# A change to a kernel

A Trainium2 kernel in raw Bass for eight cores. Each change is traced through the code before it is run; then its result is given, and at the end why.

## The inputs

From the reference program:

~~~python
kernel_name = 'mk_macaron_d1_jaxref_1024_d0da2c'
~~~

The reference program's inputs, by name, type and shape, before any split over the cores:

~~~text
L0_attn_hidden_states: float32 [8, 4096, 1024]
L0_attn_w_q: float32 [1024, 1024]
L0_attn_w_k: float32 [1024, 1024]
L0_attn_w_v: float32 [1024, 1024]
L0_attn_w_o: float32 [1024, 1024]
L0_attn_gate: float32 [1]
L0_attn_memory: float32 [1024, 1024]
L0_attn_memory_norm: float32 [1024]
L0_ffn_cn_w1: float32 [1024, 1024]
L0_ffn_cn_b1: float32 [1024]
L0_ffn_cn_w2: float32 [1024, 512]
L0_ffn_cn_b2: float32 [512]
L0_ffn_cn_w3: float32 [512, 256]
L0_ffn_cn_b3: float32 [256]
L0_ffn_cn_w4: float32 [256, 1]
L0_ffn_cn_b4: float32 [1]
L0_ffn_gc_w1: float32 [1024, 512]
L0_ffn_gc_b1: float32 [512]
L0_ffn_gc_w2: float32 [512, 256]
L0_ffn_gc_b2: float32 [256]
L0_ffn_gc_w3: float32 [256, 1]
L0_ffn_gc_b3: float32 [1]
L0_ffn_adaptive_range: float32 [1]
~~~

## The kernel

This version passes the check below. Parts that the changes do not touch are left out, as marked.

~~~python
import numpy as np
from contextlib import ExitStack
import concourse.bass as bass
import concourse.mybir as mybir
from concourse.bass_utils import run_bass_kernel_spmd
F32 = mybir.dt.float32
BF16 = mybir.dt.bfloat16
AF = mybir.ActivationFunctionType
ALU = mybir.AluOpType
AX = mybir.AxisListType
D = 1024
SEQ = 4096
DT = 8
T = 512
NB = SEQ // T
NTT = 4
# ... lines 17 to 32 left out
LAST = NB - 1
HT = T // 2
# ... lines 35 to 65 left out
class Signal:
# ... lines 67 to 71 left out
    def up(self, key, by=1):
        self.n += by
        self.counts[key] = self.n
        return self.sem, by
    def at(self, key):
        if self.final:
            return self.sem, self.counts[key]
        return self.sem, self.counts.get(key, 1)
    def now(self):
        return self.sem, self.n
class Banks:
# ... lines 83 to 86 left out
    def take(self, key):
        self.slots[key] = (self.n % 8, self.n // 8)
        self.n += 1
        return self.slots[key]
    def at(self, key):
        if self.final:
            return self.slots[key]
        return self.slots.get(key, (0, 0))
# ... lines 95 to 98 left out
def emit(plan, final):
# ... lines 100 to 117 left out
    xn1_d = nc.dram_tensor("xn1_d", [NB, T, D], BF16, kind="Internal").ap()
    xn2_d = nc.dram_tensor("xn2_d", [NB, T, D], BF16, kind="Internal").ap()
    xn3_d = nc.dram_tensor("xn3_d", [NB, T, D], BF16, kind="Internal").ap()
# ... lines 121 to 124 left out
    def sb(name, shape, dt, off=None):
        n = int(np.prod(shape[1:])) * (4 if dt == F32 else 2)
        if off is None:
            off = top[0]
            top[0] += -(-n // 32) * 32
        return nc.alloc_sbuf_tensor_at(name, shape, dt, offset=off), off
    w1, _ = sb("w1", [128, DT, D], BF16)
    w2, _ = sb("w2", [128, DT, 512], BF16)
    w3, _ = sb("w3", [128, 4, 256], BF16)
    w4r, _ = sb("w4r", [128, 2, 128], BF16)
    gw3r, _ = sb("gw3r", [128, 2, 128], BF16)
    wq_sb, xa = sb("wq_sb", [128, DT, D], BF16)
    wk_sb, _ = sb("wk_sb", [128, DT, D], BF16)
    wvo, _ = sb("wvo", [128, DT, D], BF16)
    wmo, xa3 = sb("wmo", [128, DT, D], BF16)
    x0_ring, _ = sb("x0_ring", [128, 8, D], F32, xa + 16384)
    wv_st, _ = sb("wv_st", [128, DT, D], BF16, xa)
    wo_st, _ = sb("wo_st", [128, DT, D], BF16, xa + 16384)
    mem_st, _ = sb("mem_st", [128, DT, D], BF16, xa)
    gw1a, _ = sb("gw1a", [128, DT, 512], BF16, xa)
    gw2a, _ = sb("gw2a", [128, 4, 256], BF16, xa + 8192)
    u_x, _ = sb("u_x", [128, DT, T], BF16, xa3)
    v_x, _ = sb("v_x", [128, DT, T], BF16, xa3 + 8192)
    gw1c, _ = sb("gw1c", [128, DT, 512], BF16, xa + 16384)
    gw2c, _ = sb("gw2c", [128, 4, 256], BF16, xa + 16384 + 8192)
    s_f, sf = sb("s_f", [128, DT, D], F32)
    s_bf, sbf = sb("s_bf", [128, DT, D], BF16)
    u_a, _ = sb("u_a", [128, 2, DT, T], BF16, sf)
    v_a, _ = sb("v_a", [128, 2, DT, T], BF16, sf + 16384)
    u_c, _ = sb("u_c", [128, 2, DT, T], BF16, sf)
    v_c, _ = sb("v_c", [128, 2, DT, T], BF16, sf + 16384)
    p1_a, _ = sb("p1_a", [128, DT, T], BF16, sbf)
    h1_a, _ = sb("h1_a", [128, DT, T], BF16, sbf + 8192)
    p1_c, _ = sb("p1_c", [128, DT, T], BF16, sbf)
    h1_c, _ = sb("h1_c", [128, DT, T], BF16, sbf + 8192)
    xt, _ = sb("xt", [128, 2, DT, T], BF16)
    xr, xro = sb("xr", [128, 4, D], F32)
    xtok, _ = sb("xtok", [128, NTT, D], BF16)
    xtok_b, _ = sb("xtok_b", [128, NTT, D], BF16, xro)
    r0 = top[0]
    top[0] += 40960
    ffn = {}
    for ph in "AC":
        ffn[ph] = dict(
# ... lines 169 to 171 left out
            ctr=sb("ctr_" + ph, [128, 12, 32], F32, r0 + 22528)[0],
            kt=sb("kt_" + ph, [128, 2, T], F32, r0 + 32768 if ph == "A" else xa + 8192)[0],
            xs=sb("xs_" + ph, [128, 4, T], BF16, r0 + 36864 if ph == "A" else xa + 12288)[0],
            cbf=sb("cbf_" + ph, [128, T], BF16, r0 + 30720)[0],
            th=sb("th_" + ph, [128, 3, T], F32, r0 + 24576)[0])
    tq_a, _ = sb("tq_a", [128, 2, D], F32, r0 + 8192)
    tq_7, _ = sb("tq_7", [128, NTT, D], F32, sf)
    xb0, _ = sb("xb0", [128, NTT, D], F32, sf + 16384)
    tq_c, _ = sb("tq_c", [128, NTT, D], F32, xa + 32768)
    ffn["A"].update(u=[u_a[:, 0], u_a[:, 1], u_x], v=[v_a[:, 0], v_a[:, 1], v_x], p1=p1_a, h1=h1_a)
# ... lines 182 to 188 stand in the diff
    sq, _ = sb("sq", [128, DT, T], BF16, r0 + 24576)
    a_t, _ = sb("a_t", [128, 1280], BF16, r0 + 32768)
    ebuf, _ = sb("ebuf", [128, 2, T], BF16, r0 + 36864)
    zmn, _ = sb("zmn", [128, DT, 2], BF16, r0 + 38912)
    A_OFF = [0, 512, 896, 1152]
    idb, _ = sb("idb", [128, 128], BF16)
    mask, _ = sb("mask", [128, T], BF16)
    onesz, _ = sb("onesz", [128, 128], BF16)
    pack, _ = sb("pack", [128, P_N], F32)
    ones32, _ = sb("ones32", [128, 128], F32, r0 + 24576)
    iota_a, _ = sb("iota_a", [128, 128], F32, r0 + 28672)
    iota_b, _ = sb("iota_b", [128, 128], F32, r0 + 29696)
    half, _ = sb("half", [128, 2], F32)
    misc, _ = sb("misc", [128, 16], F32)
    b4h, gb3h, kap, ar7 = (misc[:, i:i + 1] for i in range(4))
    tg, omg, gact, mnp = (misc[:, i:i + 1] for i in range(4, 8))
    c0 = {"A": misc[:, 8:9], "C": misc[:, 9:10]}
    gtan = {"A": misc[:, 10:11], "C": misc[:, 11:12]}
    gsig, actv = misc[:, 12:13], misc[:, 13:14]
    bnq, _ = sb("bnq", [128, 2, NTT, 4, 6], F32)
    mv, _ = sb("mv", [128, 2, NTT, 2], F32)
    st_r, _ = sb("st_r", [128, 32], F32)
    st_nm, _ = sb("st_nm", [128, 32], F32)
    st_nmr, _ = sb("st_nmr", [128, 32], F32)
    st_hr, _ = sb("st_hr", [128, 32], F32)
    st_ir, _ = sb("st_ir", [128, 32], F32, r0 + 24064)
    st_q, _ = sb("st_q", [128, 32], F32, r0 + 24192)
    st_mup, _ = sb("st_mup", [128, 32], F32, r0 + 24320)
    tmp, _ = sb("tmp", [128, 12, 4], F32)
    qsum, _ = sb("qsum", [128, NTT, 4], F32)
    ck, _ = sb("ck", [128, 3, NTT], F32, r0 + 24448)
    tk, _ = sb("tk", [128, 2, 8, NTT], F32)
    rlm, _ = sb("rlm", [128, 2, 2, NTT], F32, r0 + 35840)
    macc, _ = sb("macc", [128, DT, NB], F32)
    msum, _ = sb("msum", [128, DT], F32, r0 + 31744)
    m_bf, _ = sb("m_bf", [128, DT], BF16, r0 + 31776)
    h1g, _ = sb("h1g", [128, 4], BF16, r0 + 31808)
    h2g, _ = sb("h2g", [128, 2], BF16, r0 + 31840)
    zacc, _ = sb("zacc", [128, DT], F32, r0 + 35904)
    zf, _ = sb("zf", [128, DT], F32, r0 + 35936)
    assert top[0] <= 229344, top[0]
    ps = nc.alloc_psum_tensor("ps", [128, 8, 512], F32)
    def sem(name):
        return st.enter_context(nc.semaphore(name))
    def sig(name):
        return Signal(sem(name), plan.setdefault(name, {}), final)
    bank_full = [sem(f"bank_full{i}") for i in range(8)]
    bank_free = [sem(f"bank_free{i}") for i in range(8)]
    banks = Banks(plan.setdefault("banks", {}), final)
    const_ld = sig("const_ld")
# ... lines 239 to 244 stand in the diff
    xn1_st = [sig(f"xn1_st{i}") for i in range(8)]
    xn2_st = [sig(f"xn2_st{i}") for i in range(4)]
    xn3_st = [sig(f"xn3_st{i}") for i in range(4)]
# ... lines 248 to 255 left out
    pool_seq = sig("pool_seq")
# ... lines 257 to 270 left out
    ctr_ok = sig("ctr_ok")
    tok_ok = sig("tok_ok")
    norm_ok = sig("norm_ok")
    x_ok = sig("x_ok")
# ... lines 275 to 281 left out
    zmn_ok = sig("zmn_ok")
    sbf_ok = sig("sbf_ok")
    lin_ok = sig("lin_ok")
# ... lines 285 to 290 stand in the diff
        return tq_7[:, tt, :] if b == NB - 1 else tq_a[:, tt % 2, :]
    def uv_buffers(ph, b):
        return ffn[ph]["u"][SLOT[ph][b]], ffn[ph]["v"][SLOT[ph][b]]
# ... lines 294 to 297 left out
    def xr_item(ph, tile):
        return "ABC".index(ph) * 32 + tile
    def half_of(x, h):
        return x[..., h * HT:(h + 1) * HT]
# ... lines 302 to 304 left out
        bk, use = banks.at(key)
        return bank_full[bk], use + 1
    def freed_at(key):
        bk, use = banks.at(key)
        return bank_free[bk], use + 1
    def tensor_program(te):
        def take(key):
            bk, use = banks.take(key)
            if use:
                te.wait_ge(bank_free[bk], use)
            return bk
# ... lines 316 to 352 left out
        def layer2(ph, b, k):
            bks = [take(("L2", ph, b, k, et)) for et in range(4)]
            if ph == "A" and b == 0 and k == 0:
                te.wait_ge(*w2_ld.at("w2"))
# ... lines 357 to 405 left out
        def fold_group(which, g):
            src = wv_st if which == "v" else mem_st
# ... lines 408 to 538 left out
        def last_layer3(k, h):
            bks = [take(("L3", "C", LAST, k, et, h)) for et in range(2)]
            for kt, et in L3_STEPS:
                if et == 0:
                    te.wait_ge(*freed_at(("L2", "C", LAST, k, kt, h)))
                i = te.matmul(out=ps[:, bks[et], 0:HT], lhsT=w3[:, kt, et * 128:(et + 1) * 128],
                              rhs=half_of(ffn["C"]["h2"][:, kt, :], h), start=(kt == 0),
# ... lines 546 to 557 stand in the diff
                te.wait_ge(*freed_at(("L3", "C", LAST, k, kt, h)))
                i = te.matmul(out=ps[:, bk, 0:HT], lhsT=w4r[:, kt, :],
                              rhs=half_of(ffn["C"]["h3"][:, kt, :], h),
                              start=(kt == 0), stop=(kt == 1))
            i.then_inc(bank_full[bk], 1)
        def last_cycles():
            behind = None
# ... lines 565 to 579 stand in the diff
        bk = take(("ACTIVE",))
        te.wait_ge(*misc_ok.at("mn"))
        te.matmul(out=ps[:, bk, 0:1], lhsT=ones32[:, :], rhs=mnp,
                  start=True, stop=True).then_inc(bank_full[bk], 1)
# ... lines 584 to 650 left out
    def scalar_program(s):
        def normalize(ph, b, tt):
            i = 4 * b + tt
            if ph == "A" and b > 0:
                s.wait_ge(*xn2_st[tt].at(b - 1))
            elif ph == "A":
                s.wait_ge(*xn1_st[tt].at(4 * (NB - 2) + tt))
                s.wait_ge(*full_at(("M", "P", NB - 2)))
            elif ph == "B":
                s.wait_ge(*(xn3_st[tt].at(b - 1) if b > 0 else xn2_st[tt].at(NB - 1)))
                if b > 0 and tt == 0:
                    s.wait_ge(*full_at(("M", "B", b - 1)))
            elif b >= 2:
                s.wait_ge(*full_at(("M", "P", b - 2)))
                if b >= 4:
                    s.wait_ge(*xn1_st[i % 8].at(i - 8))
            if ph == "P":
                s.wait_ge(*x0_ld[i % 8].at(i))
                s.wait_ge(*stat_ok.at(i // 2))
                src, scale, bias = x0_ring[:, i % 8, :], st_r[:, i:i + 1], st_nmr[:, i:i + 1]
            elif ph == "A":
                s.wait_ge(*norm_ok.at(b))
                s.wait_ge(*x_ok.at((ph, i)))
                src, scale, bias = (xr[:, tt, :], tk[:, b % 2, 5, tt:tt + 1],
                                    tk[:, b % 2, 6, tt:tt + 1])
            else:
                s.wait_ge(*nrm_ok.at((b, tt)))
                src, scale, bias = xr[:, tt, :], st_r[:, i:i + 1], st_nmr[:, i:i + 1]
            s.activation(out=xtok_tile(ph, b, tt), in_=src, func=AF.Identity, scale=scale,
                         bias=bias).then_inc(*xn_ok.up((ph, b, tt)))
# ... lines 681 to 699 left out
        def spread(ph, b, tt):
            x, t, sc = xr[:, tt, :], spread_buffer(ph, b, tt), tk[:, b % 2]
            s.wait_ge(*tok_ok.at((ph, b)))
            s.wait_ge(*xr_ld[tt].at(xr_item(ph, 4 * b + tt)))
            if ph == "A" and b < NB - 1:
                if 4 * b + tt >= 2:
                    s.wait_ge(*x_ok.at((ph, 4 * b + tt - 2)))
            elif ph == "C" and b > 0:
                s.wait_ge(*x_ok.at((ph, 4 * b + tt - 4)))
            for q, src, m, a in ((0, 2, 1, 3), (1, 3, 2, 4), (2, 0, 2, 4), (3, 1, 1, 3)):
                i = s.activation(out=t[:, q * 256:(q + 1) * 256],
                                 in_=x[:, src * 256:(src + 1) * 256], func=AF.Identity,
                                 scale=sc[:, m, tt:tt + 1], bias=sc[:, a, tt:tt + 1])
            i.then_inc(*tq_ok.up((ph, b, tt)))
        def gelu1(ph, b, k, p):
            if k == 0:
                s.wait_ge(*freed_at(("UV", ph, b, 3 * (2 * p + 1) + 1)))
                src = pair(uv_buffers(ph, b)[0], p)
            else:
                s.wait_ge(*pre_ok.at((ph, b, k, p)))
                src = pair(ffn[ph]["p1"], p)
# ... lines 721 to 724 left out
        def gelu2(ph, b, k):
            for et in range(4):
                bk, use = banks.at(("L2", ph, b, k, et))
                s.wait_ge(bank_full[bk], use + 1)
                s.activation(out=ffn[ph]["h2"][:, et, :], in_=ps[:, bk, :], func=AF.Gelu,
                             bias=pack[:, P_B2 + et:P_B2 + et + 1]).then_inc(bank_free[bk], 1)
        def gelu3(ph, b, k):
            for et in range(2):
                bk, use = banks.at(("L3", ph, b, k, et))
                s.wait_ge(bank_full[bk], use + 1)
                s.activation(out=ffn[ph]["h3"][:, et, :], in_=ps[:, bk, :], func=AF.Gelu,
                             bias=pack[:, P_B3 + et:P_B3 + et + 1]).then_inc(bank_free[bk], 1)
        def tanh4(ph, b, k):
            if b > 0 and k == 0:
                s.wait_ge(*ctr_ok.at((ph, b - 1)))
            bk, use = banks.at(("L4", ph, b, k))
            s.wait_ge(bank_full[bk], use + 1)
            s.activation(out=ffn[ph]["th"][:, k, :], in_=ps[:, bk, :], func=AF.Tanh, scale=0.5,
                         bias=b4h).then_inc(bank_free[bk], 1)
        def gnet(ph, layer):
            bk, use = banks.at(("G", ph, layer))
            s.wait_ge(bank_full[bk], use + 1)
            if layer == 1:
                for et in range(4):
                    i = s.activation(out=h1g[:, et:et + 1], in_=ps[:, bk, et:et + 1], func=AF.Gelu,
                                     bias=pack[:, P_GB1 + et:P_GB1 + et + 1])
            elif layer == 2:
                for et in range(2):
                    i = s.activation(out=h2g[:, et:et + 1], in_=ps[:, bk, et:et + 1], func=AF.Gelu,
                                     bias=pack[:, P_GB2 + et:P_GB2 + et + 1])
            else:
                i = s.activation(out=gtan[ph], in_=ps[:, bk, 0:1], func=AF.Tanh, scale=0.5,
                                 bias=gb3h)
            i.then_inc(bank_free[bk], 1)
        def fold_group(which, g):
# ... lines 760 to 764 left out
            s.activation(out=dst[:, g // 2, 0:T], in_=ps[:, bk, :],
                         func=AF.Copy).then_inc(bank_free[bk], 1)
        def value_group(b, g):
            bk, use = banks.at(("VO", b, g))
            s.wait_ge(bank_full[bk], use + 1)
            s.activation(out=v_sb[:, g // 2, (g % 2) * T:(g % 2 + 1) * T], in_=ps[:, bk, :],
                         func=AF.Copy).then_inc(bank_free[bk], 1)
        def filler(ph, b, k, place, first=0, last=None):
            for kind, which, g in fillers(ph, b, k, place)[first:last]:
                if kind == "UV":
                    k_group(ph, which, g)
                elif kind == "F":
# ... lines 777 to 779 left out
        def cycle(ph, b, k):
            if k > 0:
                early = 2 if AHEAD[ph][b] is not None else 0
                filler(ph, b, k - 1, 2, 0, early)
# ... lines 784 to 799 stand in the diff
            gelu3(ph, b, k)
            filler(ph, b, k, 1)
# ... lines 802 to 813 stand in the diff
                         in_=half_of(pair(ffn["C"]["p1"], p), h),
                         func=AF.Gelu).then_inc(*h1_ok.up(("C", LAST, k, p, h)))
        def last_gelu2(k, h, et):
            bk, use = banks.at(("L2", "C", LAST, k, et, h))
            s.wait_ge(bank_full[bk], use + 1)
            s.activation(out=half_of(ffn["C"]["h2"][:, et, :], h), in_=ps[:, bk, 0:HT], func=AF.Gelu,
                         bias=pack[:, P_B2 + et:P_B2 + et + 1]).then_inc(bank_free[bk], 1)
        def last_gelu3(k, h):
            for et in range(2):
                bk, use = banks.at(("L3", "C", LAST, k, et, h))
                s.wait_ge(bank_full[bk], use + 1)
                s.activation(out=half_of(ffn["C"]["h3"][:, et, :], h), in_=ps[:, bk, 0:HT],
                             func=AF.Gelu,
                             bias=pack[:, P_B3 + et:P_B3 + et + 1]).then_inc(bank_free[bk], 1)
        def last_tanh(k, h):
            if k == 0 and h == 0:
                s.wait_ge(*ctr_ok.at(("C", LAST - 1)))
            bk, use = banks.at(("L4", "C", LAST, k, h))
            s.wait_ge(bank_full[bk], use + 1)
            s.activation(out=half_of(ffn["C"]["th"][:, k, :], h), in_=ps[:, bk, 0:HT], func=AF.Tanh,
                         scale=0.5, bias=b4h).then_inc(bank_free[bk], 1)
        def last_cycles():
            for k in range(3):
# ... lines 837 to 863 stand in the diff
            if n >= 2:
                s.wait_ge(*freed_at(qk_key(n - 2)))
# ... lines 866 to 877 left out
        s.activation(out=tg, in_=pack[:, P_GATE:P_GATE + 1], func=AF.Tanh,
                     scale=0.5).then_inc(*gate_ok.up("gate"))
        for tt in range(NTT):
# ... lines 881 to 898 left out
        for tt in range(1, NTT):
            normalize("P", NB - 1, tt)
# ... lines 901 to 904 left out
        gnet("A", 3)
        for b in range(NB):
# ... lines 907 to 912 stand in the diff
            for which in QK_ORDER[b]:
                for et in range(DT):
                    elu(b, which, et)
                    if b == 0 and which == "k":
                        if et % 2 == 1:
                            spread("A", NB - 1, et // 2)
                    elif b > 0 and which == "k":
# ... lines 920 to 952 left out
    def vector_program(v):
        def step(i):
            i.then_inc(*dve_seq.up(dve_seq.n))
            v.wait_ge(*dve_seq.now())
        def statistics(ph, b, tt):
# ... lines 958 to 961 left out
            if ph == "P":
                v.wait_ge(*x0_ld[(4 * b + tt) % 8].at(4 * b + tt))
                src = x0_ring[:, (4 * b + tt) % 8, :]
            else:
                v.wait_ge(*freed_at(("PL", b, tt, 1)))
                src = xr[:, tt, :]
# ... lines 968 to 972 left out
        def transposed(b):
            for bk2 in range(2, 4):
                bk, use = banks.at(("T", "P", b, bk2))
                v.wait_ge(bank_full[bk], use + 1)
                v.tensor_copy(out=pair(xt[:, b], bk2),
                              in_=ps[:, bk, :].bitcast(BF16).rearrange("p (a t) -> p a t", a=2)
                              ).then_inc(bank_free[bk], 1)
        def uv_group(ph, b, g):
# ... lines 981 to 987 left out
            if which == 1:
                v.scalar_tensor_tensor(out=u[:, et, :], in0=ps[:, bk, :],
                                       scalar=pack[:, P_B1 + et:P_B1 + et + 1],
                                       in1=ffn[ph]["kt"][:, et % 2, :], op0=ALU.add,
                                       op1=ALU.add).then_inc(bank_free[bk], 1)
            else:
                v.tensor_tensor(out=vv[:, et, :], in0=ffn[ph]["kt"][:, et % 2, :],
                                in1=ps[:, bk, :], op=ALU.subtract).then_inc(bank_free[bk], 1)
# ... lines 996 to 1009 left out
        def prepare_w1(ph):
# ... lines 1011 to 1025 left out
            v.tensor_tensor(out=w1[:, 2:4, :], in0=w1[:, 2:4, :], in1=w1[:, 6:8, :],
                            op=ALU.subtract).then_inc(*w1n_ok.up(ph))
        def token_sums(ph, b):
            bk, use = banks.at(("M", ph, b))
            v.wait_ge(bank_full[bk], use + 1)
            v.tensor_copy(out=macc[:, :, b], in_=ps[:, bk, 0:DT]).then_inc(bank_free[bk], 1)
# ... lines 1032 to 1041 left out
        def token_couplings(ph, b):
            v.wait_ge(*freed_at(("L4", ph, b, 2)))
            if b > 0:
                v.wait_ge(*tok_ok.at((ph, b - 1)))
# ... lines 1046 to 1050 left out
            i.then_inc(*ctr_ok.up((ph, b)))
        def coupled(ph, b, k):
# ... lines 1053 to 1055 left out
            v.wait_ge(*freed_at(("L4", ph, b, k - 1)))
# ... lines 1057 to 1085 left out
        def combine(ph, b, tt):
            x = xr[:, tt, :]
            v.wait_ge(*tq_ok.at((ph, b, tt)))
            v.scalar_tensor_tensor(out=x, in0=x, scalar=tk[:, b % 2, 0, tt:tt + 1],
                                   in1=spread_buffer(ph, b, tt), op0=ALU.mult,
                                   op1=ALU.add).then_inc(*x_ok.up((ph, 4 * b + tt)))
        def fold_group(which, g):
# ... lines 1093 to 1097 left out
            v.tensor_copy(out=dst[:, g // 2, T:D], in_=ps[:, bk, :]).then_inc(bank_free[bk], 1)
        def filler(ph, b, k, place):
            for n, (kind, which, g) in enumerate(fillers(ph, b, k, place)):
                if kind == "UV" and not (place == 2 and n < 2):
                    uv_group(ph, which, g)
                elif kind == "F":
                    fold_group(which, g)
        def cycle(ph, b, k):
# ... lines 1106 to 1111 stand in the diff
                filler(ph, b, k - 1, 2)
                if b > 0:
# ... lines 1114 to 1121 stand in the diff
                feature_sums(ph, AHEAD[ph][b + 1])
        def last_coupled(k, h):
            u, vv = uv_buffers("C", LAST)
            p1 = ffn["C"]["p1"]
            c = half_of(ffn["C"]["cbf"], h)
            cb = c.unsqueeze(1).broadcast_to([128, 2, HT])
            v.wait_ge(*freed_at(("L4", "C", LAST, k - 1, h)))
            step(v.tensor_scalar(out=c, in0=half_of(ffn["C"]["th"][:, k - 1, :], h),
                                 scalar1=kap, scalar2=c0["C"], op0=ALU.mult, op1=ALU.add))
            term = p1 if k == 1 else u
            for op, p in COUPLED:
                if op == "mult":
                    i = v.tensor_tensor(out=half_of(pair(term, p), h), in0=half_of(pair(vv, p), h),
                                        in1=cb, op=ALU.mult)
                    i.then_inc(*mul_ok.up(("C", LAST, k, p, h)))
                else:
                    v.wait_ge(*mul_ok.at(("C", LAST, k, p, h)))
                    i = v.tensor_tensor(out=half_of(pair(p1, p), h), in0=half_of(pair(p1, p), h),
                                        in1=half_of(pair(u, p), h), op=ALU.add)
                    i.then_inc(*pre_ok.up(("C", LAST, k, p, h)))
        def last_turn(h):
            u, vv = uv_buffers("C", LAST)
            c = half_of(ffn["C"]["cbf"], h).unsqueeze(1).broadcast_to([128, 2, HT])
            for p in range(5):
                if p < 4:
                    i = v.tensor_tensor(out=half_of(pair(u, p), h), in0=half_of(pair(u, p), h), in1=c,
                                        op=ALU.mult)
                    i.then_inc(*turn_ok.up(("C", LAST, p, h)))
                if p > 0:
                    v.wait_ge(*turn_ok.at(("C", LAST, p - 1, h)))
                    i = v.tensor_tensor(out=half_of(pair(vv, p - 1), h),
# ... lines 1153 to 1179 stand in the diff
                                    in0=x[:, src * 256:(src + 1) * 256],
                                    scalar1=sc[:, m, tt:tt + 1], scalar2=sc[:, a, tt:tt + 1],
                                    op0=ALU.mult, op1=ALU.add)
            return i
        def combine_tile(x, t, sc, tt):
            return v.scalar_tensor_tensor(out=x, in0=x, scalar=sc[:, 0, tt:tt + 1], in1=t,
# ... lines 1186 to 1228 stand in the diff
            v.wait_ge(*e_ok.at(n))
            step(v.tensor_scalar(out=ebuf[:, n % 2, :], in0=ebuf[:, n % 2, :], scalar1=1.0,
                                 scalar2=None, op0=ALU.min))
            if which == "q":
                v.scalar_tensor_tensor(out=sq[:, et, :], in0=ps[:, bk, :], scalar=1.0,
                                       in1=ebuf[:, n % 2, :], op0=ALU.add,
                                       op1=ALU.max).then_inc(bank_free[bk], 1)
            else:
                if et == 0:
                    v.wait_ge(*(sk_st.at(b - 1) if b else norm_ok.at(NB - 1)))
                v.scalar_tensor_tensor(out=sk[:, et, :], in0=ps[:, bk, :], scalar=1.0,
                                       in1=ebuf[:, n % 2, :], op0=ALU.add, op1=ALU.max,
                                       accum_out=zacc[:, et:et + 1]).then_inc(bank_free[bk], 1)
        def state(b):
            for g in range(16):
# ... lines 1244 to 1252 left out
                i.then_inc(bank_free[bk], 1)
        def attention(b):
# ... lines 1255 to 1267 left out
            for jt in range(NTT):
# ... lines 1269 to 1271 left out
                v.tensor_tensor(out=a_t[:, A_OFF[jt]:A_OFF[jt] + n], in0=ps[:, bk, 0:n],
                                in1=mask[:, 0:n], op=ALU.mult).then_inc(bank_free[bk], 1)
# ... lines 1274 to 1279 left out
            v.tensor_scalar(out=rlm[:, 0, :, :],
                            in0=ps[:, bk, 0:2 * NTT].rearrange("p (t c) -> p c t", c=2),
                            scalar1=EPS, scalar2=None, op0=ALU.max).then_inc(bank_free[bk], 1)
            v.wait_ge(bank_free[bk], use + 1)
# ... lines 1284 to 1296 left out
            for tt in range(NTT):
                if b == 0:
                    v.wait_ge(*xb0_ld[tt].at("ld"))
                    v.wait_ge(*xr_st[tt].at(xr_item("A", 4 * (NB - 1) + tt)))
                    v.wait_ge(*xn_ok.at(("A", NB - 1, tt)))
                else:
                    v.wait_ge(*xr_ld[tt].at(xr_item("B", 4 * b + tt)))
                for eh in range(2):
# ... lines 1305 to 1308 left out
                    v.scalar_tensor_tensor(out=x, in0=ps[:, bk, :], scalar=rlm[:, 0, 1, tt:tt + 1],
                                           in1=x0, op0=ALU.mult, op1=ALU.add).then_inc(bank_free[bk], 1)
                    v.wait_ge(bank_free[bk], use + 1)
                    bk, use = banks.at(("PL", b, tt, eh))
                    v.wait_ge(bank_full[bk], use + 1)
                    v.scalar_tensor_tensor(out=x, in0=ps[:, bk, :], scalar=rlm[:, 0, 0, tt:tt + 1],
                                           in1=x, op0=ALU.mult, op1=ALU.add).then_inc(bank_free[bk], 1)
                statistics("B", b, tt)
            if b == 0:
                v.wait_ge(*x_ok.at(("A", 4 * NB - 1)))
# ... lines 1319 to 1340 left out
        bk, use = banks.at(("ACTIVE",))
        v.wait_ge(bank_full[bk], use + 1)
        v.tensor_scalar(out=actv, in0=ps[:, bk, 0:1], scalar1=EPS, scalar2=None,
                        op0=ALU.is_ge).then_inc(bank_free[bk], 1)
        v.wait_ge(bank_free[bk], use + 1)
        v.tensor_tensor(out=gact, in0=gsig, in1=actv, op=ALU.mult).then_inc(*misc_ok.up("misc"))
        v.wait_ge(*misc_ok.at("misc"))
        for tt in range(NTT):
# ... lines 1349 to 1373 left out
        for b in range(NB):
            for k in range(3):
# ... lines 1376 to 1381 stand in the diff
        for g in range(NG):
            uv_group("C", 0, g)
# ... lines 1384 to 1392 left out
    def gpsimd_program(g):
        def step(i):
            i.then_inc(*pool_seq.up(pool_seq.n))
            g.wait_ge(*pool_seq.now())
        def tt_(o, a, b, op):
            step(g.tensor_tensor(out=o, in0=a, in1=b, op=op))
        def ts_(o, a, s1, s2, op0, op1=None):
            if op1 is None:
                step(g.tensor_scalar(out=o, in0=a, scalar1=s1, scalar2=None, op0=op0))
            else:
                step(g.tensor_scalar(out=o, in0=a, scalar1=s1, scalar2=s2, op0=op0, op1=op1))
# ... lines 1404 to 1444 left out
        def couplings(ph, b):
# ... lines 1446 to 1448 left out
            g.wait_ge(*ctr_ok.at((ph, b)))
            g.wait_ge(*c0_ok.at(ph))
            if b > 1:
                g.wait_ge(*x_ok.at((ph, 4 * (b - 2) + 3)))
# ... lines 1453 to 1471 left out
            g.tensor_tensor(out=o[4], in0=t[7], in1=t[8],
                            op=ALU.subtract).then_inc(*tok_ok.up((ph, b)))
            if ph == "A":
                g.wait_ge(*tok_ok.at((ph, b)))
# ... lines 1476 to 1480 left out
                tt_(t[2], t[2], t[4], ALU.add)
                tt_(t[2], t[2], st_q[:, c], ALU.mult)
                tt_(t[4], t[1], st_mup[:, c], ALU.mult)
                tt_(t[6], t[4], t[4], ALU.mult)
                tt_(t[2], t[2], t[6], ALU.subtract)
                ts_(t[2], t[2], LN_EPS, None, ALU.add)
                tt_(o[5], t[2], half[:, 0:1].broadcast_to([128, 4]), ALU.pow)
# ... lines 1488 to 1526 stand in the diff
            g.wait_ge(*(freed_at(("PL", b, tt, 1)) if ph == "B" else x_ok.at((ph, i))))
            g.dma_start(out=dst[i * 128:(i + 1) * 128, :],
                        in_=xr[:, tt, :]).then_inc(*xr_st[tt].up(xr_item(ph, i), 16))
        def store_normalized(ph, b, tt):
            dst, signal = (xn2_d, xn2_st[tt]) if ph == "A" else (xn3_d, xn3_st[tt])
            g.wait_ge(*xn_ok.at((ph, b, tt)))
            g.dma_start(out=dst[b, tt * 128:(tt + 1) * 128, :],
                        in_=xtok[:, tt, :]).then_inc(*signal.up(b, 16))
        def load(dst, src, n, step, signal, key):
            for t in range(0, n, step):
                g.dma_start(out=dst[:, t:t + step, :],
                            in_=src[:, t:t + step, :]).then_inc(*signal.up(key, 16))
# ... lines 1539 to 1558 left out
        load(wo_st, woT, DT, 4, wv_ld, "ld")
        g.wait_ge(*freed_at(("G", "A", 2)))
        load(wv_st, wv, DT, 4, wv_ld, "ld")
# ... lines 1562 to 1570 stand in the diff
                load(mem_st, memT, DT, 4, mem_ld, "ld")
            if b == FOLD_M + 1:
                g.wait_ge(*freed_at(("F", "m", 14)))
                g.wait_ge(*freed_at(("F", "m", 15)))
                load(wq_sb, wqT, DT, 4, wqk_ld[0], "ld")
# ... lines 1576 to 1585 stand in the diff
            store_normalized("A", NB - 1, tt)
        for b in range(NB):
# ... lines 1588 to 1591 left out
            for tt in range(NTT):
                tile_statistics(b, tt)
                store_tile("B", b, tt)
                if tt > 0:
                    store_normalized("B", b, tt - 1)
            store_normalized("B", b, NTT - 1)
# ... lines 1598 to 1615 stand in the diff
            for tt in range(NTT):
                i = 4 * b + tt
                n = xr_item(ph, i)
# ... lines 1619 to 1622 left out
                if n >= 4:
                    q.wait_ge(*xr_st[tt].at(n - 4))
# ... lines 1625 to 1627 left out
                q.dma_start(out=xr[:, tt, :],
                            in_=src[i * 128:(i + 1) * 128, :]).then_inc(*xr_ld[tt].up(n, 16))
        def load_first():
            q.wait_ge(*mul_ok.at(("A", NB - 1, 2, 3)))
            for tt in range(NTT):
                q.wait_ge(*xr_st[tt].at(xr_item("A", tt)))
                q.dma_start(out=xb0[:, tt, :],
                            in_=x1_d[tt * 128:(tt + 1) * 128, :]).then_inc(*xb0_ld[tt].up("ld", 16))
        def load_last():
            q.wait_ge(*full_at(("PL", LAST, NTT - 1, 1)))
            for tt in range(NTT):
                i = 4 * LAST + tt
                q.wait_ge(*xr_st[tt].at(xr_item("B", i)))
                q.dma_start(out=xr_7[:, tt, :],
                            in_=x2_d[i * 128:(i + 1) * 128, :]).then_inc(*xr_7_ld[tt].up("ld", 16))
        def load_xt(ph, b):
            src = {"A": xn1_d, "B": xn2_d, "C": xn3_d}[ph]
# ... lines 1645 to 1660 left out
        def transpose_sk(b):
# ... lines 1662 to 1666 left out
                q.wait_ge(*full_at(("S", b - 1, 15)))
            else:
# ... lines 1669 to 1674 stand in the diff
            q.dma_start(out=xn1_d[i // 4, i % 4 * 128:(i % 4 + 1) * 128, :],
                        in_=xtok_tile("P", i // 4, i % 4)).then_inc(*xn1_st[i % 8].up(i, 16))
# ... lines 1677 to 1691 left out
        load_tiles("A", 0)
# ... lines 1693 to 1696 left out
            load_tiles("A", b)
# ... lines 1698 to 1709 left out
        load_tiles("C", 0)
        load_xt("C", 2)
        for b in range(1, NB):
            if b + 2 < NB:
                load_xt("C", b + 2)
# ... lines 1715 to 1720 stand in the diff
        blk.vector(vector_program)
        blk.gpsimd(gpsimd_program)
# ... lines 1723 to 1765 left out
~~~

## The check

Each version is built for the chip and then run in the instruction-level simulator with its race detector on. The run must end, and the outputs must be finite and agree with the reference within bounds. A version can fail by a data race, a semaphore race, a deadlock, NaN or inf, wrong values, a read of memory that it has not written, or a refusal by the build. The simulator fills memory that was never written with NaN and refuses most reads of bytes that still belong to an earlier tile. The race detector takes semaphore waits and drains, with what follows from them, as order. Queue order serves between TensorE's matmuls and transposes, except in the row-tile case below; on another engine it does not order a compute instruction's write after an earlier compute instruction's read, whatever the distance. It also counts as data races, when nothing orders them, two engines on one PSUM bank and 32-partition quadrant, reads included; two matmuls from different row tiles of one tiling mode into one bank and quadrant; and two Pool instructions in which different Q7 cores both read or both write the same 16 partitions, the cores being counted from each operand's start partition. A wait on an engine's compute instruction covers its earlier compute instructions. Most reads of SBUF or PSUM bytes last written under another tensor's name are refused, padding included.

## Change 1, to the kernel above

~~~diff
--- before.py
+++ after.py
@@ -182,7 +182,7 @@
     ffn["C"].update(u=[u_c[:, 0], u_c[:, 1]], v=[v_c[:, 0], v_c[:, 1]], p1=p1_c, h1=h1_c)
     xr_7, _ = sb("xr_7", [128, NTT, D], F32, xa3)
     tq_7c, _ = sb("tq_7c", [128, NTT, D], F32, r0)
-    lin, _ = sb("lin", [128, 2, 5, NTT], F32, r0 + 24064)
+    lin, _ = sb("lin", [128, 2, 2, NTT], F32, r0 + 24064)
     v_sb, _ = sb("v_sb", [128, NTT, D], BF16, r0)
     skt, _ = sb("skt", [128, NTT, D], BF16, r0 + 8192)
     sk, _ = sb("sk", [128, DT, T], BF16, r0 + 16384)
@@ -239,6 +239,7 @@
     x0_ld = [sig(f"x0_ld{i}") for i in range(8)]
     xr_ld = [sig(f"xr_ld{i}") for i in range(4)]
     xb0_ld = [sig(f"xb0_ld{i}") for i in range(4)]
+    last_st = sig("last_st")
     xr_7_ld = [sig(f"xr_7_ld{i}") for i in range(4)]
     xr_st = [sig(f"xr_st{i}") for i in range(4)]
     xt_ld = [sig(f"xt_ld{i}") for i in range(2)]
@@ -285,6 +286,7 @@
     tkl_ok = sig("tkl_ok")
     tql_ok = sig("tql_ok")
     tqa_ok = sig("tqa_ok")
+    tqp_ok = sig("tqp_ok")
     def spread_buffer(ph, b, tt):
         if ph == "C":
             return tq_c[:, tt, :]
@@ -546,12 +548,6 @@
                               stop=(kt == 3))
                 if kt == 3:
                     i.then_inc(bank_full[bks[et]], 1)
-        def keep_clock(key, n):
-            bk = take(key)
-            for _ in range(n):
-                i = te.matmul(out=ps[:, bk, 0:HT], lhsT=w2[:, 0, 0:128], rhs=w2[:, 0, 0:HT],
-                              start=True, stop=True)
-            i.then_inc(bank_free[bk], 1)
         def last_layer4(k, h):
             bk = take(("L4", "C", LAST, k, h))
             for kt in range(2):
@@ -565,15 +561,13 @@
             for k in range(3):
                 for h in range(2):
                     bks = []
+                    if behind is not None:
+                        last_layer3(*behind)
                     last_layer2(k, h, bks, [(kt, et) for kt in range(2) for et in range(4)])
                     if behind is not None:
-                        last_layer3(*behind)
+                        last_layer4(*behind)
                     last_layer2(k, h, bks, [(kt, et) for kt in range(2, 5) for et in range(4)])
-                    if behind is not None:
-                        last_layer4(*behind)
                     last_layer2(k, h, bks, [(kt, et) for et in range(4) for kt in range(5, DT)])
-                    if behind is not None:
-                        keep_clock(("W", k, h), 8)
                     behind = k, h
             last_layer3(*behind)
             last_layer4(*behind)
@@ -784,16 +778,12 @@
                 for p in range(4):
                     gelu1(ph, b, k, p)
                 filler(ph, b, k - 1, 2, early)
-            if b > 0 and k == 1:
-                spread(ph, b - 1, 1)
-                if ph == "A":
-                    normalize("A", b - 1, 0)
-            if b > 0 and k == 2 and ph == "A":
-                normalize("A", b - 1, 1)
-            if ph == "A" and b > 1 and k == 0:
-                normalize("A", b - 2, 3)
             gelu2(ph, b, k)
             filler(ph, b, k, 0)
+            if ph == "A" and b > 1 and k < 2:
+                normalize("A", b - 2, 2 + k)
+            if ph == "A" and b > 0 and k == 2:
+                normalize("A", b - 1, 0)
             if k == 2 and b + 1 < NB:
                 for p in range(3):
                     gelu1(ph, b + 1, 0, p)
@@ -802,12 +792,12 @@
             if k == 2 and b + 1 < NB:
                 gelu1(ph, b + 1, 0, 3)
             tanh4(ph, b, k)
-            if b > 0 and k < 2:
-                spread(ph, b - 1, 2 * k)
+            if b > 0:
+                spread(ph, b - 1, k)
             if b > 0 and k == 2:
                 spread(ph, b - 1, 3)
                 if ph == "A":
-                    normalize("A", b - 1, 2)
+                    normalize("A", b - 1, 1)
         def last_gelu1(k, h, p):
             s.wait_ge(*pre_ok.at(("C", LAST, k, p, h)))
             s.activation(out=half_of(pair(ffn["C"]["h1"], p), h),
@@ -837,27 +827,26 @@
                 for h in range(2):
                     nxt = (k, 1) if h == 0 else (k + 1, 0)
                     first = nxt[0] == 0 or nxt[0] == 3
-                    last_gelu2(k, h, 0)
-                    last_gelu2(k, h, 1)
+                    for et in range(4):
+                        last_gelu2(k, h, et)
                     if not first:
                         last_gelu1(*nxt, 0)
-                    last_gelu2(k, h, 2)
+                    last_gelu3(k, h)
                     if not first:
                         last_gelu1(*nxt, 1)
-                    last_gelu2(k, h, 3)
+                    last_tanh(k, h)
                     if not first:
                         last_gelu1(*nxt, 2)
                         last_gelu1(*nxt, 3)
-                    last_gelu3(k, h)
-                    last_tanh(k, h)
-            s.wait_ge(*tkl_ok.at(1))
-            s.wait_ge(*xr_7_ld[2].at("ld"))
-            sc = tk[:, LAST % 2]
-            for q, src, m, a in ((0, 2, 1, 3), (1, 3, 2, 4), (2, 0, 2, 4), (3, 1, 1, 3)):
-                i = s.activation(out=tq_7c[:, 2, q * 256:(q + 1) * 256],
-                                 in_=xr_7[:, 2, src * 256:(src + 1) * 256], func=AF.Identity,
-                                 scale=sc[:, m, 2:3], bias=sc[:, a, 2:3])
-            i.then_inc(*tqa_ok.up(2))
+            for tt in (0, 2):
+                s.wait_ge(*tkl_ok.at(tt // 2))
+                s.wait_ge(*xr_7_ld[tt].at("ld"))
+                sc = tk[:, LAST % 2]
+                for q, src, m, a in ((0, 2, 1, 3), (1, 3, 2, 4), (2, 0, 2, 4), (3, 1, 1, 3)):
+                    i = s.activation(out=tq_7c[:, tt, q * 256:(q + 1) * 256],
+                                     in_=xr_7[:, tt, src * 256:(src + 1) * 256], func=AF.Identity,
+                                     scale=sc[:, m, tt:tt + 1], bias=sc[:, a, tt:tt + 1])
+                i.then_inc(*tqa_ok.up(tt))
         def elu(b, which, et):
             n = qk_index(which, b, et)
             bk, use = banks.at(("QK", which, b, et))
@@ -907,6 +896,7 @@
             for k in range(3):
                 if b > 0 or k > 0:
                     cycle("A", b, k)
+        normalize("A", NB - 2, 2)
         normalize("A", NB - 2, 3)
         nc.scalar.preload_act_table_set("exp_and_others")
         for b in range(NB):
@@ -1106,6 +1096,7 @@
             if k == 0 and b > 0:
                 token_couplings(ph, b - 1)
                 if b > 1:
+                    combine(ph, b - 2, 2)
                     combine(ph, b - 2, 3)
             if k > 0:
                 coupled(ph, b, k)
@@ -1114,8 +1105,6 @@
                     combine(ph, b - 1, k - 1)
                 if k == 1:
                     turn(ph, b)
-                elif b > 0:
-                    combine(ph, b - 1, 2)
             filler(ph, b, k, 0)
             filler(ph, b, k, 1)
             if k == 2 and b + 1 < NB and AHEAD[ph][b + 1] is not None:
@@ -1153,27 +1142,33 @@
                                         in0=half_of(pair(vv, p - 1), h),
                                         in1=half_of(pair(u, p - 1), h), op=ALU.subtract)
             step(i)
-        def last_columns(k, h):
-            v.wait_ge(*freed_at(("L4", "C", LAST, k, h)))
-            if k == 0 and h == 0:
-                v.wait_ge(*tok_ok.at(("C", LAST - 1)))
-            row = half_of(ffn["C"]["th"][:, k, :], h)
-            n = 4 * k + 2 * h
+        def last_columns(k, h=None):
+            row, n = ffn["C"]["th"][:, 0:2, :].rearrange("p k t -> p (k t)"), slice(0, 8)
+            if k == 2:
+                row, n = half_of(ffn["C"]["th"][:, 2, :], h), slice(8 + 2 * h, 10 + 2 * h)
+                v.wait_ge(*freed_at(("L4", "C", LAST, 2, h)))
             for q in range(4):
-                i = v.transpose(out=ffn["C"]["ctr"][32 * q:32 * q + 32, n:n + 2, :],
+                i = v.transpose(out=ffn["C"]["ctr"][32 * q:32 * q + 32, n, :],
                                 in_=row[32 * q:32 * q + 32, :].rearrange(
                                     "p (a t) -> p a t", t=128)[:, :, 32 * q:32 * q + 32])
             i.then_inc(*ctr_ok.up(("C", LAST, k, h)))
         def last_scalars(h):
-            n = 8 + 2 * h
-            o = tk[:, LAST % 2, 0:5, 2 * h:2 * h + 2]
-            th = ffn["C"]["ctr"][:, n:n + 2, 0].unsqueeze(1).broadcast_to([128, 5, 2])
+            c = slice(2 * h, 2 * h + 2)
+            o = tk[:, LAST % 2]
+            th = ffn["C"]["ctr"][:, 8 + 2 * h:10 + 2 * h, 0].unsqueeze(1).broadcast_to([128, 2, 2])
+            nm = st_nm[:, 4 * LAST + 2 * h:4 * LAST + 2 * h + 2].unsqueeze(1).broadcast_to([128, 2, 2])
             v.wait_ge(*ctr_ok.at(("C", LAST, 2, h)))
             v.wait_ge(*lin_ok.at("lin"))
             v.wait_ge(*x_ok.at(("C", 4 * LAST - 5)))
-            step(v.tensor_tensor(out=o, in0=lin[:, 1, :, 2 * h:2 * h + 2], in1=th, op=ALU.mult))
-            v.tensor_tensor(out=o, in0=o, in1=lin[:, 0, :, 2 * h:2 * h + 2],
-                            op=ALU.add).then_inc(*tkl_ok.up(h))
+            step(v.tensor_tensor(out=o[:, 0:2, c], in0=lin[:, 1, 0:2, c], in1=th, op=ALU.mult))
+            step(v.tensor_tensor(out=o[:, 0:2, c], in0=o[:, 0:2, c], in1=lin[:, 0, 0:2, c], op=ALU.add))
+            v.tensor_tensor(out=o[:, 3, c], in0=o[:, 0, c], in1=o[:, 1, c], op=ALU.add)
+            v.tensor_tensor(out=o[:, 4, c], in0=o[:, 0, c], in1=o[:, 1, c], op=ALU.subtract)
+            step(v.tensor_scalar(out=o[:, 2, c], in0=o[:, 1, c], scalar1=-1.0, scalar2=None,
+                                 op0=ALU.mult))
+            v.tensor_tensor(out=o[:, 3:5, c], in0=o[:, 3:5, c], in1=nm, op=ALU.mult)
+            v.tensor_scalar(out=o[:, 0, c], in0=o[:, 0, c], scalar1=1.0, scalar2=None,
+                            op0=ALU.add).then_inc(*tkl_ok.up(h))
         def spread_tile(x, t, sc, tt):
             for q, src, m, a in ((0, 2, 1, 3), (1, 3, 2, 4), (2, 0, 2, 4), (3, 1, 1, 3)):
                 i = v.tensor_scalar(out=t[:, q * 256:(q + 1) * 256],
@@ -1186,43 +1181,42 @@
                                           op0=ALU.mult, op1=ALU.add)
         def last_but_one(tt):
             n = 4 * (LAST - 1) + tt
-            v.wait_ge(*tok_ok.at(("C", LAST - 1)))
-            v.wait_ge(*xr_ld[tt].at(xr_item("C", n)))
-            sc = tk[:, (LAST - 1) % 2]
-            step(spread_tile(xr[:, tt, :], tq_c[:, tt, :], sc, tt))
-            combine_tile(xr[:, tt, :], tq_c[:, tt, :], sc, tt).then_inc(*x_ok.up(("C", n)))
+            v.wait_ge(*tqp_ok.at(tt))
+            combine_tile(xr[:, tt, :], tq_c[:, tt, :], tk[:, (LAST - 1) % 2],
+                         tt).then_inc(*x_ok.up(("C", n)))
         def last_spread(tt):
             v.wait_ge(*tkl_ok.at(tt // 2))
             v.wait_ge(*xr_7_ld[tt].at("ld"))
             spread_tile(xr_7[:, tt, :], tq_7c[:, tt, :], tk[:, LAST % 2], tt).then_inc(*tql_ok.up(tt))
         def last_combine(tt):
-            v.wait_ge(*(tqa_ok if tt == 2 else tql_ok).at(tt))
+            v.wait_ge(*(tqa_ok if tt % 2 == 0 else tql_ok).at(tt))
             combine_tile(xr_7[:, tt, :], tq_7c[:, tt, :], tk[:, LAST % 2],
                          tt).then_inc(*x_ok.up(("C", 4 * LAST + tt)))
         def last_cycles():
             token_couplings("C", LAST - 1)
+            combine("C", LAST - 2, 2)
             combine("C", LAST - 2, 3)
-            for h in range(2):
-                last_coupled(1, h)
-                last_turn(h)
-                last_columns(0, h)
+            last_coupled(1, 0)
+            last_turn(0)
+            last_coupled(1, 1)
+            last_turn(1)
+            last_coupled(2, 0)
+            last_coupled(2, 1)
+            last_columns(1)
             last_but_one(0)
-            last_coupled(2, 0)
-            last_columns(1, 0)
-            last_coupled(2, 1)
-            last_columns(1, 1)
-            for tt in range(1, NTT):
-                last_but_one(tt)
+            last_but_one(1)
             last_columns(2, 0)
             last_scalars(0)
-            for tt in range(2):
-                last_spread(tt)
-                last_combine(tt)
+            last_spread(1)
+            last_combine(1)
+            last_combine(0)
             last_columns(2, 1)
             last_scalars(1)
             last_spread(3)
             last_combine(3)
             last_combine(2)
+            last_but_one(2)
+            last_but_one(3)
         def elu(b, which, et):
             n = qk_index(which, b, et)
             bk, use = banks.at(("QK", which, b, et))
@@ -1376,6 +1370,7 @@
                 if b > 0 or k > 0:
                     cycle("A", b, k)
         token_couplings("A", NB - 1)
+        combine("A", NB - 2, 2)
         combine("A", NB - 2, 3)
         for b in range(NB):
             attention(b)
@@ -1488,39 +1483,36 @@
                 tt_(t[4], st_nm[:, c], t[4], ALU.subtract)
                 g.tensor_tensor(out=o[6], in0=t[4], in1=o[5],
                                 op=ALU.mult).then_inc(*norm_ok.up(b))
+        def pool_spread(tt):
+            b = LAST - 1
+            x, t, sc = xr[:, tt, :], tq_c[:, tt, :], tk[:, b % 2]
+            g.wait_ge(*tok_ok.at(("C", b)))
+            g.wait_ge(*xr_ld[tt].at(xr_item("C", 4 * b + tt)))
+            g.wait_ge(*x_ok.at(("C", 4 * b + tt - 4)))
+            for q, src, m, a in ((0, 2, 1, 3), (1, 3, 2, 4), (2, 0, 2, 4), (3, 1, 1, 3)):
+                i = g.tensor_scalar(out=t[:, q * 256:(q + 1) * 256],
+                                    in0=x[:, src * 256:(src + 1) * 256],
+                                    scalar1=sc[:, m, tt:tt + 1], scalar2=sc[:, a, tt:tt + 1],
+                                    op0=ALU.mult, op1=ALU.add)
+            i.then_inc(*tqp_ok.up(tt))
         def last_couplings():
             n = slice(4 * LAST, 4 * LAST + 4)
-            hr, nm = (x[:, n].unsqueeze(1).broadcast_to([128, 2, NTT]) for x in (st_hr, st_nm))
+            hr = st_hr[:, n].unsqueeze(1).broadcast_to([128, 2, NTT])
             base, slope = lin[:, 0], lin[:, 1]
             t = tmp
-            g.wait_ge(*ctr_ok.at(("C", LAST, 1, 1)))
+            g.wait_ge(*ctr_ok.at(("C", LAST, 1, None)))
             ts_(ck[:, 0:2, :], ffn["C"]["ctr"][:, 0:8, 0].rearrange("p (k t) -> p k t", k=2),
                 kap, c0["C"], ALU.mult, ALU.add)
             tt_(t[:, 0, :], ck[:, 0, :], ck[:, 1, :], ALU.mult)
             ts_(t[:, 0, :], t[:, 0, :], -1.0, 1.0, ALU.mult, ALU.add)
             tt_(t[:, 1, :], ck[:, 0, :], ck[:, 1, :], ALU.add)
             tt_(t[:, 2:4, :], t[:, 0:2, :], hr, ALU.mult)
-            ts_(t[:, 4:6, :], t[:, 2:4, :], -1.0, None, ALU.mult)
-            tt_(t[:, 6, :], t[:, 2, :], t[:, 3, :], ALU.add)
-            tt_(t[:, 7, :], t[:, 2, :], t[:, 3, :], ALU.subtract)
-            tt_(base[:, 3:5, :], t[:, 6:8, :], nm, ALU.mult)
-            ts_(base[:, 0, :], t[:, 2, :], 1.0, None, ALU.add)
-            ts_(base[:, 1, :], t[:, 3, :], 0.0, None, ALU.add)
-            ts_(base[:, 2, :], t[:, 5, :], 0.0, None, ALU.add)
-            ts_(slope[:, 0, :], t[:, 5, :], 0.0, None, ALU.add)
+            ts_(slope[:, 0, :], t[:, 3, :], -1.0, None, ALU.mult)
             ts_(slope[:, 1, :], t[:, 2, :], 0.0, None, ALU.add)
-            ts_(slope[:, 2, :], t[:, 4, :], 0.0, None, ALU.add)
-            ts_(slope[:, 3, :], base[:, 4, :], 0.0, None, ALU.add)
-            ts_(slope[:, 4, :], base[:, 3, :], -1.0, None, ALU.mult)
-            ts_(t[:, 0:5, :], slope[:, :, :], c0["C"], None, ALU.mult)
-            tt_(base[:, :, :], base[:, :, :], t[:, 0:5, :], ALU.add)
+            ts_(t[:, 4:6, :], slope[:, :, :], c0["C"], None, ALU.mult)
+            tt_(base[:, :, :], t[:, 2:4, :], t[:, 4:6, :], ALU.add)
             g.tensor_scalar(out=slope[:, :, :], in0=slope[:, :, :], scalar1=kap, scalar2=None,
                             op0=ALU.mult).then_inc(*lin_ok.up("lin"))
-        def store_last(tt):
-            i = 4 * LAST + tt
-            g.wait_ge(*x_ok.at(("C", i)))
-            g.dma_start(out=out[i * 128:(i + 1) * 128, :],
-                        in_=xr_7[:, tt, :]).then_inc(*xr_st[tt].up(xr_item("C", i), 16))
         def store_tile(ph, b, tt):
             dst = {"A": x1_d, "B": x2_d, "C": out}[ph]
             i = 4 * b + tt
@@ -1562,9 +1554,10 @@
         for b in range(1, NB + 1):
             couplings("A", b - 1)
             if b > 1:
-                store_normalized("A", b - 2, 2)
-                store_tile("A", b - 2, 3)
-                store_normalized("A", b - 2, 3)
+                store_normalized("A", b - 2, 1)
+                for tt in (2, 3):
+                    store_tile("A", b - 2, tt)
+                    store_normalized("A", b - 2, tt)
             if b == FOLD_V + 1:
                 g.wait_ge(*freed_at(("F", "v", 14)))
                 g.wait_ge(*freed_at(("F", "v", 15)))
@@ -1576,10 +1569,9 @@
             if b == FOLD_M + 2:
                 load(wk_sb, wkT, DT, 4, wqk_ld[1], "ld")
             if b < NB:
-                for tt in range(3):
-                    store_tile("A", b - 1, tt)
-                    if tt < 2:
-                        store_normalized("A", b - 1, tt)
+                store_tile("A", b - 1, 0)
+                store_tile("A", b - 1, 1)
+                store_normalized("A", b - 1, 0)
         for tt in range(NTT):
             store_tile("A", NB - 1, tt)
         for tt in range(NTT):
@@ -1598,18 +1590,15 @@
         for b in range(LAST):
             couplings("C", b)
             if b > 0:
+                store_tile("C", b - 1, 2)
                 store_tile("C", b - 1, 3)
             if b < LAST - 1:
-                for tt in range(3):
-                    store_tile("C", b, tt)
-        store_tile("C", LAST - 1, 0)
-        last_couplings()
-        for tt in (1, 2, 3):
-            store_tile("C", LAST - 1, tt)
-        for tt in (0, 1, 3, 2):
-            store_last(tt)
+                store_tile("C", b, 0)
+                store_tile("C", b, 1)
         for tt in range(NTT):
-            g.wait_ge(*xr_st[tt].at(xr_item("C", 4 * (NB - 1) + tt)))
+            pool_spread(tt)
+            if tt == 1:
+                last_couplings()
     def sync_program(q):
         def load_tiles(ph, b):
             src = {"A": hs, "B": x1_d, "C": x2_d}[ph]
@@ -1669,6 +1658,12 @@
                 q.wait_ge(*x_ok.at(("A", 4 * NB - 5)))
             q.dma_start(out=skt[:, :, :], in_=sk_d[b],
                         transpose=True).then_inc(*skt_ld.up(b, 16))
+        def store_last(b, tt):
+            i = 4 * b + tt
+            q.wait_ge(*x_ok.at(("C", i)))
+            q.dma_start(out=out[i * 128:(i + 1) * 128, :],
+                        in_=(xr_7 if b == LAST else xr)[:, tt, :]
+                        ).then_inc(*(last_st if b == LAST else xr_st[tt]).up(xr_item("C", i), 16))
         q.dma_start(out=pack[:, :], in_=packed).then_inc(*const_ld.up("pack", 16))
         def store_normalized(i):
             q.wait_ge(*xn_ok.at(("P", i // 4, i % 4)))
@@ -1715,6 +1710,12 @@
             if b < LAST:
                 load_tiles("C", b)
         load_last()
+        for b, tt in ((LAST - 1, 0), (LAST - 1, 1), (LAST, 1), (LAST, 0), (LAST, 3), (LAST, 2),
+                      (LAST - 1, 2), (LAST - 1, 3)):
+            store_last(b, tt)
+        for tt in range(NTT):
+            q.wait_ge(*xr_st[tt].at(xr_item("C", 4 * (LAST - 1) + tt)))
+        q.wait_ge(*last_st.now())
     with nc.Block() as blk:
         blk.tensor(tensor_program)
         blk.scalar(scalar_program)
~~~

### Trace

1. The diff, hunk by hunk.
 - `lin` shrinks from [128,2,5,4] to [128,2,2,4] F32 at r0+24064.
 - New signals: `last_st` and `tqp_ok`.
 - Tensor: `keep_clock` goes. `last_layer3` now precedes layer 2, and `last_layer4` sits after kt 0-1. Bank rotation changes.
 - Scalar `cycle`: spreads 0, 1, then 2 and 3; the A normalizations move later. `last_cycles` is reordered and spreads tiles 0 and 2 (`tqa_ok`). An extra `normalize("A", NB - 2, 2)` follows the A loop.
 - Vector: tile 2's combine moves to the next block. `last_columns` does k=0 and k=1 in one call. `last_scalars` is rewritten, `last_but_one` only combines, and `last_cycles` is reordered.
 - Pool: `pool_spread` is added, `last_couplings` shortened, and stores are rearranged.
 - Sync: `store_last` moves here, with final waits.

2. `lin` operands. `base` and `slope` are [128,2,4]. `slope[:,0]` is -t3, `slope[:,1]` is t2, `t[:,4:6]` is slope times c0, and `base` is `t[:,2:4]` plus that. All 16 floats are written under the name `lin` before `lin_ok`, and `last_scalars` waits on `lin_ok`. The last slope op follows a stepped read of slope. This closes.

3. Are the values of `last_scalars` the old ones? The old row 0 is 1+t2-c·t3, row 1 is t3+c·t2, row 2 is its negative, row 3 is ((t2+t3)+c(t2-t3))·nm, and row 4 is ((t2-t3)-c(t2+t3))·nm. The new rows o0+o1 and o0-o1 times nm match, and the 1 is added to row 0 last. The `step` on row 2 waits after rows 3 and 4 are formed, so the in-place multiply and the +1 are ordered. The algebra holds.

4. Tensor tail banks. Each later half takes L3×2, L2×4, L4×1, seven in all; the take eight back is the preceding half's neighbour. From (1,0) on, L2's fourth take needs the previous L2's third bank, which `last_gelu2` frees before that half's L3 can finish. There L4's take needs the previous L2's fourth bank, freed likewise. The removed `keep_clock` took and freed its own bank, so no other wait depended on it. For (1,0): tensor L3(0,1) needs gelu2(0,1); layer 2 kt 0-1 needs gelu1(1,0,0); L4(0,1) needs gelu3(0,1); kt 4 onward needs gelu1 p2, which follows tanh(0,1). The scalar order is gelu2×4, gelu1 p0, gelu3, p1, tanh, p2, p3. No cycle.

5. A-phase schedule, middle trip b=3. Vector k=0: couplings of block 2, combine (1,2) and (1,3). Scalar k=0: normalize (1,2), then spread (2,0), which waits for `x_ok` 4·2+0-2=6, tile (1,2). Pool trip 3: couplings 2, store_normalized (1,1) (normalized at the end of scalar cycle 2), store (1,2), store_normalized (1,2), then (1,3), normalized at k=1, then tiles (2,0), (2,1), combined at k=1 and k=2, and normalized (2,0) at k=2. Every wait points backwards. At the end, NB-2 tiles 2 and 3 are combined after `token_couplings("A", NB - 1)` and normalized after the loop, and Pool trip NB stores them. Does `couplings("A", b)` overwrite `tk` rows 5-6 while normalize b-2 reads them? Pool's `store_normalized(b-2, 3)` one trip earlier waits on `xn_ok` first, so it does not.

6. C-phase. Pool b=6: couplings 6, then stores of (5,2), (5,3), whose combines open the vector's `last_cycles`. Sync's `load_tiles("C", 6)` waits for those stores, and `pool_spread` waits for the loads. Its `x_ok` wait, tiles of block 5, guards the `tq_c` slots. `pool_spread` operands are SBUF only; each Q7 core keeps to its own 16 partitions. This closes.

7. Removed waits in `last_columns`. The old code had `v.wait_ge(*freed_at(("L4", "C", LAST, k, h)))` and, for k=0, h=0, `v.wait_ge(*tok_ok.at(("C", LAST - 1)))`. The new k=1 branch has neither.
 - The tanh rows: is `th[:, 0:2]` complete? `last_coupled(1, h)` waits for L4 of k=0 and `last_coupled(2, h)` for k=1, both halves, and all precede `last_columns(1)`. This half closes.
 - The `ctr` rows: `last_columns(1)` writes `ctr[:, 0:8, :]` by transposes. The earlier contents are block 6's columns, published by `token_couplings("C", LAST - 1)` with `ctr_ok` (C,6) and awaited by Pool's `couplings("C", 6)` (`g.wait_ge(*ctr_ok.at((ph, b)))`). The consuming lines 1453-1471 are left out, but `last_couplings` shows the same kind of read of `ctr`, and `token_couplings` itself waits for `tok_ok` of the preceding block before rewriting it.

8. Does another wait order Pool's read of block 6 before that write? Vector waits before `last_columns(1)`:
 - `token_couplings(6)`: `freed_at` L4 (C,6,2) and `tok_ok` (C,5). One block too early.
 - `combine("C", 5, 2)` and `(5, 3)`: `tq_ok` from scalar `spread`, which waits for `tok_ok` (C,5). Also too early.
 - `last_coupled`, `last_turn`: `freed_at` L4 of block 7, the vector's own `mul_ok`, `turn_ok` and `dve_seq`.
 The L4 frees come from `last_tanh`, whose extra wait is `ctr_ok` (C,6), a vector signal made before the Pool read. Scalar `spread("C", 6, ...)` no longer exists anywhere. `gelu1` waits on vector `pre_ok`.

9. Could Pool's progress reach the vector through DMA? `xt` for block 7 is loaded on sync at b=5, before `load_tiles("C", 5)` and after `load_tiles("C", 4)`; the latter needs stores of block 3, of which tiles 2 and 3 are issued by Pool after couplings 4. `spread("C", 5, tt)` needs tile loads of block 5, hence stores of block 4, tiles 2 and 3 of which follow couplings 5. Neither depends on couplings 6. The stores of (5,2) and (5,3), which do follow couplings 6, gate the block 6 loads, read by `pool_spread`, and what sync issues behind them, none of which Vector waits for before `last_columns(1)`. The first vector wait that implies `tok_ok` (C,6) is `tqp_ok` in `last_but_one(0)`, issued after `last_columns(1)`. The Trainium skill's overview says engines are ordered only by semaphores, so the Pool read and Vector write of `ctr` are unordered. In time the write usually comes much later, with finite values, but the detector goes by waits.

10. Remaining places. `last_columns(2, h)` and `last_scalars` come after `last_but_one(0)`, so they are covered. `tk[:, 1]` is rewritten after `x_ok` of tile 23, the last reader. `tq_7c` tile 0 moves to the scalar after its last tanh, which is later than before. Sync's stores wait in the order (6,0),(6,1),(7,1),(7,0),(7,3),(7,2),(6,2),(6,3), the order of the vector's increments; `last_st` is only awaited in full. Transpose shapes are [32,8,32] on both sides in `last_columns(1)` and [32,2,32] in `last_columns(2, h)`. No deadlock appears.

11. Forecast: the one fault found is the unordered overwrite of `ctr_C` columns 0-7 by `last_columns(1)` against Pool's `couplings("C", LAST - 1)`. The ordering is missing on every schedule, so a data race should be reported. The residual doubt is that the Pool lines reading `ctr` are left out.

Verdict before the run: it fails with a data race (chance of passing: 10 in 100).

### Result

The version failed with a data race.

~~~text
RaceCondition: Single-core race (core 0)
WRITE(ctr_C_87) without proper synchronization with prior op READ(ctr_C_87) which is Pool instruction #832, but this WRITE is only synchronized with Pool instructions through #827.
Prior Instruction I-18959 :  PL TensorScalarPtr out=[dt.float32@ck_126_set:[[12, 128], [1, 12]]] in=[dt.float32@ctr_C_87_set:[[384, 128], [32, 12]], dt.float32@misc_114_set+2:[[16, 128], [1, 1]], dt.float32@misc_114_set+9:[[16, 128], [1, 1]]] op0=AluOpType.mult reverse0=False op1=AluOpType.add reverse1=False apply_transpose=False is_tensor_scalar_addr=False is_scalar_tensor_tensor=False is_tensor_tensor_scan=False negate_second_output=False  update:S[pool_seq]++1
Current Instruction I-17238 : DVE StreamTranspose out=[dt.float32@ctr_C_87_set:[[384, 32], [1, 256]]] in=[dt.float32@th_C_91_set:[[1536, 32], [128, 8], [1, 32]]] 
~~~

## Trying a fix

Steps 7 to 9 found it: the DVE StreamTranspose I-17238 is `last_columns(1)`, and the Pool read #832, I-18959, is likely the first operation of `couplings("C", LAST - 1)`. The vector's waits reach only Pool #827. The removed wait on `tok_ok` must return.

~~~diff
--- before.py
+++ after.py
@@ -1203,4 +1203,5 @@
             last_coupled(2, 0)
             last_coupled(2, 1)
+            v.wait_ge(*tok_ok.at(("C", LAST - 1)))
             last_columns(1)
             last_but_one(0)
~~~

`tok_ok` for block 6 is raised after Pool's read of `ctr`, so the transposes become ordered, and those of `last_columns(2, h)` with them. Its producer needs `ctr_ok` (C,6), `x_ok` of tile 19 and stores of tiles combined earlier, all ahead of the new wait, so no cycle appears. The doubt left is a second fault in the rewritten tail, hidden until now, or in unprinted buffer overlaps. Chance of passing: 86 in 100.

The patched version stopped with an error in the simulator.

~~~text
RuntimeError: Attempt to update semaphore #138 xr_st0 but it's being used by a software dma
~~~

### A second try, on top of the first

The first fault appears gone: the run got past `last_columns(1)`. An error it hid now shows. The message names `xr_st0`, semaphore #138, as in use by a software DMA. Pool's `store_tile` raises `xr_st[tt]` through `g.dma_start`, which is software DMA in the Trainium skill's DMA page. The change's `store_last` raises the same `xr_st[tt]` for block `LAST - 1` through `q.dma_start`, a hardware one; its first call, (LAST - 1, 0), names `xr_st[0]`. That call waits for `x_ok` of tile 24, which `last_but_one(0)` gives after `last_columns(1)`. `xr_st[1]` to `xr_st[3]` have the same slip. A repair that keeps these stores on sync can use a semaphore that only sync's DMAs raise. `last_st` is one, awaited in full at the end, so all eight stores use it and the four final waits on `xr_st` go.

~~~diff
--- before.py
+++ after.py
@@ -1665,5 +1665,5 @@
             q.dma_start(out=out[i * 128:(i + 1) * 128, :],
                         in_=(xr_7 if b == LAST else xr)[:, tt, :]
-                        ).then_inc(*(last_st if b == LAST else xr_st[tt]).up(xr_item("C", i), 16))
+                        ).then_inc(*last_st.up(xr_item("C", i), 16))
         q.dma_start(out=pack[:, :], in_=packed).then_inc(*const_ld.up("pack", 16))
         def store_normalized(i):
@@ -1715,6 +1715,4 @@
                       (LAST - 1, 2), (LAST - 1, 3)):
             store_last(b, tt)
-        for tt in range(NTT):
-            q.wait_ge(*xr_st[tt].at(xr_item("C", 4 * (LAST - 1) + tt)))
         q.wait_ge(*last_st.now())
     with nc.Block() as blk:
~~~

Sync's DMAs no longer touch `xr_st`, and `last_st` has no Pool user. Eight stores add 128, the count `now()` gives, so the final wait covers every one. No printed load waits for the `xr_st` counts of block `LAST - 1`; Pool's stores of block `LAST - 2` are still awaited by `load_tiles("C", LAST - 1)`. What remains is a further fault in the tail, past this stop, or one in a left-out line. Chance of passing: 86 in 100.

The patched version passed the check.

The run confirms both edits together; the patched version was not run on a chip. The restored `tok_ok` wait cures the race and costs Vector only a wait before `last_columns(1)`. The `last_st` edit ends the mixing of Pool and sync DMAs on `xr_st`, and the stores stay on sync. It gives up a separate count per slot for block `LAST - 1`. The first try's "likely" rested on left-out lines of `couplings`.

## Why change 1 failed

The rule of the race comes from the check's statement and the message: another engine's write after a read must be ordered by a semaphore wait that implies the read's completion. Before the change, the `tok_ok` wait in `last_columns(0, 0)` gave that order. For phase C, `tok_ok` is raised by the last instruction of `couplings`, after its reads, so the restored wait is a real cure.

The second run gives the other rule: a semaphore in use by software DMAs may not be raised by another kind of update, here a sync DMA. Before the change every printed increment of `xr_st` came from Pool's DMAs. A wait in full at the end does not help, since the update itself is refused.

On a chip the order is missing too: the Trainium skill's overview says engines synchronize only through semaphores. Many halves of matmul work separate the two, so whether the overlap occurs is not run.

The trace in hindsight. Steps 7 to 9 decided the race: 7 found the dropped wait, 8 and 9 showed that no other wait or DMA route carries `tok_ok` ("C", 6) to Vector before `last_columns(1)`.

Step 8 has one slip: "Scalar `spread("C", 6, ...)` no longer exists anywhere". In the earlier kernel the printed Vector `last_but_one` spread block 6 itself with `spread_tile`; the change moved that work to Pool. It is true that no such Scalar spread exists; the slip is in "no longer", which implies that there had been one. The finding does not depend on it.

Step 7 rested partly on a left-out line, the `ctr` read inside `couplings`; the message prints that read and settles the doubt kept in step 11.

The trace missed the second fault, which the race hid. Step 10 checked the order of sync's stores and the wait on `last_st`, but not which kind of DMA had already raised `xr_st[tt]`. The patched version passed only with both mended.

To carry over. When a rewrite merges or moves the writes to a buffer that another engine reads, list each wait of the old writer that goes with it. For each, find a wait that implies the reader's completion and is issued before the new write. When a DMA moves from Pool to sync, list every other DMA that raises its semaphore, and give it a separate one if any of them stays on Pool.
